# A change to a kernel

A Trainium2 kernel in raw Bass. Each change is traced through the code before it is run; then its result is given, and at the end why.

## The inputs

From the reference program:

~~~python
kernel_name = 'mk_xattn_seq_d1_seqx_r2_879c67'
_drawn_inputs = setup_inputs
def setup_inputs(seed: int=0):
    np.random.seed(seed)
    _w = jnp.asarray
    def _rec_inputs():
        import jax
        import jax.numpy as jnp
        _rk = jax.random.key(seed)
        x = 7.22e-05 + 1 * jax.random.normal(jax.random.fold_in(_rk, 1), (32, 256, 1024), jnp.float32)
        _lenS = 256 - jax.random.randint(jax.random.fold_in(_rk, 7), (32,), 0, max(1, 256 // 4) + 1, jnp.int32)
        _lenS2 = 256 - jax.random.randint(jax.random.fold_in(_rk, 8), (32,), 0, max(1, 256 // 4) + 1, jnp.int32)
        _ctx_2048P = jax.random.normal(jax.random.fold_in(_rk, 11), (32, 16, 1024), jnp.float32)
        _ctx_2048c = jax.random.dirichlet(jax.random.fold_in(_rk, 511), 0.3 * jnp.ones((16,), jnp.float32), (32, 256))
        _ctx_2048t = jnp.einsum('bsk,bkd->bsd', _ctx_2048c, _ctx_2048P)
        _ctx_2048t = _ctx_2048t * jax.lax.rsqrt(jnp.mean(jnp.square(_ctx_2048t)) + 1e-12) * 0.953939
        ctx_2048 = 4.13588e-05 + 0.999923 * (_ctx_2048t + 0.3 * jax.random.normal(jax.random.fold_in(_rk, 611), (32, 256, 1024), jnp.float32))
        return (x, ctx_2048)
    x, ctx_2048 = _rec_inputs()
    def _L0_xattn_setup():
        import jax, jax.numpy as jnp
        import numpy as np
        B, C, N = (8, 256, 1024)
        key = jax.random.key(seed)
        ks = jax.random.split(key, 7)
        s = 1.0 / np.sqrt(C)
        return {'x': jax.random.normal(ks[0], (B, C, N), dtype=jnp.float32), 'y': jax.random.normal(ks[1], (B, C, N), dtype=jnp.float32), 'w_qk': jax.random.normal(ks[2], (C, C), dtype=jnp.float32) * s, 'w_v': jax.random.normal(ks[3], (C, C), dtype=jnp.float32) * s, 'b_v': jax.random.normal(ks[4], (C,), dtype=jnp.float32) * s, 'w_t': jax.random.normal(ks[5], (C, C), dtype=jnp.float32) * s, 'b_t': jax.random.normal(ks[6], (C,), dtype=jnp.float32) * s}
    _L0_xattn_all = _L0_xattn_setup()
    _L0_xattn_in = {k: v for k, v in _L0_xattn_all.items() if k in ('w_qk', 'w_v', 'b_v', 'w_t', 'b_t')}
    del _L0_xattn_all
    return {'x': x, 'ctx_2048': ctx_2048, 'L0_xattn_w_qk': _L0_xattn_in['w_qk'], 'L0_xattn_w_v': _L0_xattn_in['w_v'], 'L0_xattn_b_v': _L0_xattn_in['b_v'], 'L0_xattn_w_t': _L0_xattn_in['w_t'], 'L0_xattn_b_t': _L0_xattn_in['b_t']}
def setup_inputs(seed=0):
    import zlib
    import numpy as np
    out = dict(_drawn_inputs(seed))
    spreads = {}
    factors = {}
    for name, (base, spread) in spreads.items():
        noise = np.random.default_rng([zlib.crc32(name.encode()), seed]).standard_normal(out[name].shape)
        drawn = base * np.exp(spread * noise) if base else spread * noise
        out[name] = jnp.asarray(drawn.astype(out[name].dtype))
    for name, factor in factors.items():
        out[name] = (out[name] * factor).astype(out[name].dtype)
    return out
~~~

## The kernel

This version passes the check below. Parts that the changes do not touch are left out, as marked.

~~~python
import concourse.bass as bass
from concourse import mybir
from concourse.alu_op_type import AluOpType as ALU
from contextlib import ExitStack
FP32 = mybir.dt.float32
FP32R = mybir.dt.float32r
ACT = mybir.ActivationFunctionType
AX = mybir.AxisListType
P = 128
Q = 32
BANK = 512
EPS = 1e-07
BIG = 3.0e38
WARM = 4
DMA = 16
Y_A11, Y_A12, Y_A22, Y_S1, Y_S2, Y_S3, Y_S4 = range(7)
B_11, B_N22, B_N21, B_T1, B_T2N, B_T4, B_T3 = range(7)
EV_S1, EV_U2, EV_U3, EV_S5 = range(4)
T_1, T_2N, T_4, T_3 = range(4)
def xattn_kernel(nc: bass.Bass, x: bass.AP, y: bass.AP, w_qk: bass.AP, w_v: bass.AP, b_v: bass.AP,
                 w_t_T: bass.AP, b_t: bass.AP, out: bass.AP):
    B, C, N = x.shape
    KT = C // P
    NT = N // P
    NP = NT // 2
    NH = N // BANK
# ... lines 27 to 32 left out
    with ctx:
        def sb(name, shape, dt=FP32):
            return ctx.enter_context(nc.sbuf_tensor(name, shape, dt))
        def sem(name):
            return ctx.enter_context(nc.semaphore(name))
        g_hi, g_lo = sb("g_hi", [P, KT, C], FP32R), sb("g_lo", [P, KT, C], FP32R)
        wtT_hi, wtT_lo = sb("wtT_hi", [P, KT, C], FP32R), sb("wtT_lo", [P, KT, C], FP32R)
        x_sb = [sb(f"x_sb{i}", [P, KT, N]) for i in range(2)]
        x_hi = [sb(f"x_hi{i}", [P, KT, N], FP32R) for i in range(2)]
        x_lo = [sb(f"x_lo{i}", [P, KT, N], FP32R) for i in range(2)]
        y_raw = sb("y_raw", [P, 8, BANK])
        y_hi, y_lo = sb("y_hi", [P, 7, BANK], FP32R), sb("y_lo", [P, 7, BANK], FP32R)
        gx_hi, gx_lo = sb("gx_hi", [P, 7, BANK], FP32R), sb("gx_lo", [P, 7, BANK], FP32R)
        neg_b11 = sb("neg_b11", [P, BANK])
        ev = sb("ev", [P, 4, BANK])
        t_raw = ev
# ... lines 49 to 52 left out
        colsum = sb("colsum", [P, N])
        turn_buf = sb("turn_buf", [P, N])
        res = sb("res", [P, KT, N])
        sb("gap_hnT", [P, 112])
        hnT_hi, hnT_lo = sb("hnT_hi", [P, KT, C], FP32R), sb("hnT_lo", [P, KT, C], FP32R)
        bv_sb, bt_sb = sb("bv_sb", [P, KT]), sb("bt_sb", [P, KT])
        eps_wb, bias, neg_bias = sb("eps_wb", [P, KT]), sb("bias", [P, KT]), sb("neg_bias", [P, KT])
# ... lines 60 to 63 left out
        wqk_sb = res[:, 0, 0:KT * C].rearrange("p (k c) -> p k c", k=KT)
        wv_sb = res[:, 0, KT * C:2 * KT * C].rearrange("p (k c) -> p k c", k=KT)
        wtT_sb = res[:, 1, 0:KT * C].rearrange("p (k c) -> p k c", k=KT)
        pv = ctx.enter_context(nc.psum_tensor("pv", [P, KT, N], FP32))
        row_a = ctx.enter_context(nc.psum_tensor("row_a", [P, N], FP32))
        row_b = ctx.enter_context(nc.psum_tensor("row_b", [P, N], FP32))
        left, right = slice(0, BANK), slice(BANK, N)
        bank_a, bank_e = row_a[:, left], row_a[:, right]
        bank_c, bank_b = row_b[:, left], row_b[:, right]
        wqk_in, weights_in, y_in = sem("wqk_in"), sem("weights_in"), sem("y_in")
        x_in = [sem(f"x_in{kt}") for kt in range(KT)]
        out_stored = [sem(f"out_stored{mt}") for mt in range(KT)]
        zeros_made, eps_made = sem("zeros_made"), sem("eps_made")
        setup_mm, setup_dve = sem("setup_mm"), sem("setup_dve")
        setup_y, g_split, t_lo_first = sem("setup_y"), sem("g_split"), sem("t_lo_first")
        a_hi_done, a_lo_done = sem("a_hi_done"), sem("a_lo_done")
        wtT_hi_done, wtT_lo_done, bias_in = sem("wtT_hi_done"), sem("wtT_lo_done"), sem("bias_in")
        g_done, z_done = sem("g_done"), sem("z_done")
        b_done, e_done, row_a_done, row_b_done = sem("b_done"), sem("e_done"), sem("row_a_done"), sem("row_b_done")
        pv_done, w_done = sem("pv_done"), sem("w_done")
        x_hi_done, y_hi_done, x_biased = sem("x_hi_done"), sem("y_hi_done"), sem("x_biased")
        neg_b11_made, gx_hi_done, t_hi_done = sem("neg_b11_made"), sem("gx_hi_done"), sem("t_hi_done")
        b_copied, e_copied = sem("b_copied"), sem("e_copied")
        exp_done, p_hi_done, z_hi_done = sem("exp_done"), sem("p_hi_done"), sem("z_hi_done")
        gx_lo_done, t_made = sem("gx_lo_done"), sem("t_made")
        max_done, inv_done = sem("max_done"), sem("inv_done")
        p_lo_done, z_lo_done, acc_done = sem("p_lo_done"), sem("z_lo_done"), sem("acc_done")
        turned, s_parted, s_gathered = sem("turned"), sem("s_parted"), sem("s_gathered")
        s_summed, s_inverted, s_shared = sem("s_summed"), sem("s_inverted"), sem("s_shared")
        s_spread = sem("s_spread")
# ... lines 94 to 104 stand in the diff
            with eng.Fori(0, (B - 4) // 2) as i:
                middle(2 * i + 2, 0)
                middle(2 * i + 3, 1)
            middle(B - 2, 0)
            last(B - 1)
        @block.sync
        def _(sp):
            def load_x(b, par, kt):
                sp.dma_start(x_sb[par][:, kt, :], x_dram[b][:, kt, :]).then_inc(x_in[kt], DMA)
            def load_y(b):
                sp.dma_start(y_raw[:, 0, :], y_dram[b][:, 0, BANK:N]).then_inc(y_in, DMA)
                sp.dma_start(y_raw[:, 2:4, :], y_dram[b][:, 1, :].rearrange("p (h n) -> p h n", h=NH)
                             ).then_inc(y_in, DMA)
                sp.dma_start(y_raw[:, 1, :], y_dram[b][:, 0, 0:BANK]).then_inc(y_in, DMA)
            def store(b, mt):
                sp.wait_ge(out_ready, KT * b + mt + 1)
                sp.dma_start(out_dram[b][:, mt, :], res[:, mt, :]).then_inc(out_stored[mt], DMA)
            def batch(b, par, first=False, last=False):
# ... lines 123 to 126 left out
                for t in range(KT):
                    if not first:
                        store(b - 1, t)
                    if not last:
                        load_x(b + 1, 1 - par, t)
            sp.dma_start(wqk_sb, by_channel(w_qk)).then_inc(wqk_in, DMA)
# ... lines 133 to 135 left out
            sp.dma_start(wtT_sb, by_channel(w_t_T)).then_inc(weights_in, DMA)
            sp.dma_start(wv_sb, by_channel(w_v)).then_inc(weights_in, DMA)
            with nc.allow_non_contiguous_dma(reason="256 biases, once"):
                sp.dma_start(bv_sb[:, :], b_v.rearrange("(k p) -> p k", p=P)).then_inc(bias_in, DMA)
                sp.dma_start(bt_sb[:, :], b_t.rearrange("(k p) -> p k", p=P)).then_inc(bias_in, DMA)
            run_batches(sp, lambda b: batch(b, 0, first=True), lambda b: batch(b, 1), batch,
                        lambda b: batch(b, 1, last=True))
            for q, mt, cols in ((3, 1, right), (0, 0, left), (2, 1, slice(0, C))):
                sp.wait_ge(last_out[q], 1)
                sp.dma_start(out_dram[B - 1][:, mt, cols], res[:, mt, cols]).then_inc(out_stored[mt], DMA)
            sp.wait_ge(out_stored[0], DMA * B)
            sp.wait_ge(out_stored[1], DMA * (B + 1))
            sp.wait_ge(last_stored, 2 * DMA)
        @block.gpsimd
        def _(pool):
            def x_low(b, par, kt):
                pool.wait_ge(x_hi_done, KT * b + kt + 1)
                nc.gpsimd.tensor_tensor(x_lo[par][:, kt, :], x_sb[par][:, kt, :],
                                        x_hi[par][:, kt, :].bitcast(FP32), ALU.subtract).then_inc(x_lo_done, 1)
            def y_sums(b):
                pool.wait_ge(y_in, 3 * DMA * (b + 1))
                nc.gpsimd.tensor_tensor(y_raw[:, 4, :], y_raw[:, 0, :], y_raw[:, 3, :], ALU.add).then_inc(summed, 1)
                nc.gpsimd.tensor_tensor(y_raw[:, 6, :], y_raw[:, 0, :], y_raw[:, 1, :], ALU.add).then_inc(summed, 1)
                pool.wait_ge(summed, 4 * b + 1)
                nc.gpsimd.tensor_tensor(y_raw[:, 5, :], y_raw[:, 4, :], y_raw[:, 1, :], ALU.add).then_inc(summed, 1)
                pool.wait_ge(summed, 4 * b + 3)
                nc.gpsimd.tensor_tensor(y_raw[:, 7, :], y_raw[:, 5, :], y_raw[:, 2, :], ALU.add).then_inc(summed, 1)
            def y_low(b, t, sums=False):
                of, cols = 3 if sums else 0, slice(t * P, (t + 1) * P)
                pool.wait_ge(y_hi_done, NP * b + t + 1)
                nc.gpsimd.tensor_tensor(y_lo[:, of:, cols], y_raw[:, 1 + of:8, cols], y_hi[:, of:, cols].bitcast(FP32),
                                        ALU.subtract).then_inc(y_lo_done, 1)
            def t_three(b):
                pool.wait_ge(t_made, 3 * b + 2)
                nc.gpsimd.tensor_tensor(t_raw[:, T_3, :], neg_b11[:, :], t_raw[:, T_2N, :],
                                        ALU.subtract).then_inc(t3_made, 1)
            def t_low(b, h, tiles=1):
                pool.wait_ge(t_hi_done, 2 * b + h + 1)
                nc.gpsimd.tensor_tensor(gx_lo[:, 3 + 2 * h:5 + 2 * h, :], t_raw[:, 2 * h:2 * h + 2, :],
                                        gx_hi[:, 3 + 2 * h:5 + 2 * h, :].bitcast(FP32),
                                        ALU.subtract).then_inc(t_lo_done, tiles)
            def batch(b, par, last=False):
                if not last:
                    y_sums(b + 1)
                    y_low(b + 1, 0)
                    for kt in range(KT):
                        x_low(b + 1, 1 - par, kt)
# ... lines 183 to 192 left out
            nc.gpsimd.tensor_tensor(y_lo[:, 0:3, 0:P], y_raw[:, 1:4, 0:P], y_hi[:, 0:3, 0:P].bitcast(FP32),
                                    ALU.subtract).then_inc(a_lo_done, 1)
            nc.gpsimd.tensor_tensor(y_raw[:, 7, :], y_raw[:, 5, :], y_raw[:, 2, :], ALU.add).then_inc(summed, 4)
# ... lines 196 to 200 left out
            pool.wait_ge(wtT_hi_done, 1)
            nc.gpsimd.tensor_tensor(wtT_lo[:, :, :], wtT_sb, wtT_hi[:, :, :].bitcast(FP32),
                                    ALU.subtract).then_inc(wtT_lo_done, 1)
            run_batches(pool, lambda b: batch(b, 0), lambda b: batch(b, 1), batch,
                        lambda b: batch(b, 1, last=True))
            for r in range(2):
                pool.wait_ge(last_scaled, r + 1)
# ... lines 208 to 213 stand in the diff
        @block.scalar
        def _(act):
            def x_high(b, par, kt, early=False):
                act.wait_ge(x_in[kt], DMA * (b + 1))
                if not early:
                    act.wait_ge(w_done, KT * (b - 1))
                nc.scalar.activation(x_hi[par][:, kt, :], x_sb[par][:, kt, :], ACT.Copy).then_inc(x_hi_done, 1)
            def x_bias(b, par, kt):
# ... lines 222 to 227 stand in the diff
                if not first:
                    act.wait_ge(row_b_done, NP * (b - 1) + t + 1)
                nc.scalar.activation(y_hi[:, of:, cols], y_raw[:, 1 + of:8, cols], ACT.Copy).then_inc(y_hi_done, 1)
            def gx_high(b, first=False):
                act.wait_ge(g_done, 4 * b + 1)
                if not first:
                    act.wait_ge(t3_made, b)
                nc.scalar.activation(neg_b11[:, :], row_b[:, left], ACT.Copy, scale=-1.0).then_inc(neg_b11_made, 1)
                nc.scalar.activation(gx_hi[:, B_11, :], row_b[:, left], ACT.Copy).then_inc(gx_hi_done, 1)
# ... lines 237 to 239 left out
                nc.scalar.activation(gx_hi[:, B_N22, :], row_a[:, left], ACT.Copy, scale=-1.0).then_inc(gx_hi_done, 1)
                act.wait_ge(g_done, 4 * b + 4)
                nc.scalar.activation(gx_hi[:, B_N21, :], row_a[:, right], ACT.Copy, scale=-1.0).then_inc(gx_hi_done, 1)
            def t_high(b, h):
# ... lines 244 to 246 left out
                nc.scalar.activation(gx_hi[:, 3 + 2 * h:5 + 2 * h, :], t_raw[:, 2 * h:2 * h + 2, :],
                                     ACT.Copy).then_inc(t_hi_done, 1)
            def z_high(b, h, first=False):
                act.wait_ge(z_done, 2 * b + h + 1)
                src = pv[:, h, :] if first else (row_b, row_a)[h][:, :]
                nc.scalar.activation(z_hi[:, h * NP:(h + 1) * NP, :],
                                     src.rearrange("p (t o) -> p t o", t=NP), ACT.Copy).then_inc(z_hi_done, 1)
            def copy_b(b, t, n, to, scale):
                act.wait_ge(b_done, 3 * (NP * b + t) + n + 1)
                nc.scalar.activation(ev[:, to, :], bank_b, ACT.Copy, scale=scale).then_inc(b_copied, 1)
# ... lines 257 to 259 left out
            def exponent(b, t, r):
                j = 2 * t + r
                act.wait_ge(max_done, NT * b + j + 1)
                nc.scalar.activation(p_sb[r][:, :], p_sb[r][:, :], ACT.Exp, scale=-1.0,
                                     bias=neg_max[:, j:j + 1], accum_out=row_sum[:, j:j + 1]).then_inc(exp_done, 1)
# ... lines 265 to 276 left out
            def pair(b, par, t, first=False, second=False, last=False):
                if t == 0 and first:
                    act.wait_ge(t_lo_first, 1)
# ... lines 280 to 282 left out
                if t == 0 and first:
                    nc.scalar.activation(wtT_hi[:, :, :], wtT_sb, ACT.Copy).then_inc(wtT_hi_done, 1)
# ... lines 285 to 305 left out
                if t >= 2 and not last:
                    x_high(b + 1, 1 - par, t - 2, early=first)
                copy_b(b, t, 2, EV_U3, 1.0)
                if t == 0 and first:
                    y_high(0, 3, first=True)
                if t == 2 and first:
                    y_high(1, 0)
# ... lines 313 to 318 stand in the diff
                    p_high(b, t, 0, first)
                if t == 2 and not last and not first:
                    y_high(b + 1, 1)
                if t == NP - 1 and last:
                    p_scaled(b, t, 0)
                if t == NP - 1:
# ... lines 325 to 327 left out
            def batch(b, par, first=False, last=False):
                for t in range(NP):
                    pair(b, par, t, first, last=last)
                if not last:
# ... lines 332 to 334 left out
                    if first:
                        act.wait_ge(setup_dve, 5)
# ... lines 337 to 343 left out
            act.wait_ge(y_in, 3 * DMA)
            nc.scalar.activation(y_hi[:, 0:3, 0:P], y_raw[:, 1:4, 0:P], ACT.Copy).then_inc(a_hi_done, 1)
            gx_high(0, first=True)
            y_high(0, 0, first=True, sums=True)
            t_high(0, 0)
            y_high(0, 1, first=True)
            t_high(0, 1)
# ... lines 351 to 360 stand in the diff
        @block.vector
        def _(dve):
            setup_steps = [0]
            def setup(ins):
                setup_steps[0] += 1
                ins.then_inc(setup_dve, 1)
                dve.wait_ge(setup_dve, setup_steps[0])
            def b_low(b, k, of, src, sign):
                dve.wait_ge(gx_hi_done, 3 * b + k + 1)
                hi = gx_hi[:, of, :].bitcast(FP32)
                if sign > 0:
                    nc.vector.tensor_tensor(gx_lo[:, of, :], src, hi, ALU.subtract).then_inc(gx_lo_done, 1)
                else:
                    nc.vector.scalar_tensor_tensor(out=gx_lo[:, of, :], in0=src, scalar=-1.0, in1=hi, op0=ALU.mult,
                                                   op1=ALU.subtract).then_inc(gx_lo_done, 1)
            h_ps = pv[:, 0, KT * C:2 * KT * C].rearrange("p (k c) -> p k c", k=KT)
            wb_ps = pv[:, 1, N - KT:N]
            def split_hnT():
                dve.wait_ge(setup_mm, KT + 1)
                setup(nc.vector.tensor_scalar(hnT_hi[:, :, :], h_ps, -1.0, None, ALU.mult))
                setup(nc.vector.scalar_tensor_tensor(out=hnT_lo[:, :, :], in0=h_ps, scalar=-1.0,
                                                     in1=hnT_hi[:, :, :].bitcast(FP32), op0=ALU.mult,
                                                     op1=ALU.subtract))
            def gx_parts(b, first=False):
                b_low(b, 0, B_11, row_b[:, left], 1)
                dve.wait_ge(neg_b11_made, b + 1)
                dve.wait_ge(g_done, 4 * b + 2)
                nc.vector.tensor_tensor(t_raw[:, T_1, :], row_b[:, right], neg_b11[:, :],
                                        ALU.add).then_inc(t_made, 1)
                dve.wait_ge(t_made, 3 * b + 1)
                dve.wait_ge(gx_hi_done, 3 * b + 2)
                nc.vector.tensor_tensor(t_raw[:, T_2N, :], t_raw[:, T_1, :], row_a[:, left],
                                        ALU.subtract).then_inc(t_made, 1)
                if first:
                    split_hnT()
                else:
                    b_low(b, 1, B_N22, row_a[:, left], -1)
                dve.wait_ge(t_made, 3 * b + 2)
                dve.wait_ge(gx_hi_done, 3 * b + 3)
                nc.vector.scalar_tensor_tensor(out=t_raw[:, T_4, :], in0=row_a[:, right], scalar=-1.0,
                                               in1=t_raw[:, T_2N, :], op0=ALU.mult,
                                               op1=ALU.subtract).then_inc(t_made, 1)
                b_low(b, 2, B_N21, row_a[:, right], -1)
                if first:
                    dve.wait_ge(t_hi_done, 1)
                    nc.vector.tensor_tensor(gx_lo[:, 3:5, :], t_raw[:, 0:2, :], gx_hi[:, 3:5, :].bitcast(FP32),
                                            ALU.subtract).then_inc(t_lo_first, 1)
                    b_low(b, 1, B_N22, row_a[:, left], -1)
            def z_low(b, h):
                dve.wait_ge(z_hi_done, 2 * b + h + 1)
                rows = slice(h * NP, (h + 1) * NP)
                src = (row_b, row_a)[h][:, :] if b > 0 else pv[:, h, :]
                nc.vector.tensor_tensor(z_lo[:, rows, :], src.rearrange("p (t o) -> p t o", t=NP),
                                        z_hi[:, rows, :].bitcast(FP32), ALU.subtract).then_inc(z_lo_done, 1)
            def energy_out(b, t, r):
                j = 2 * t + r
                if r == 0:
# ... lines 418 to 426 left out
                nc.vector.tensor_tensor_reduce(out=p_sb[r][:, :], in0=(row_a, row_b)[r][:, :],
                                               in1=ev[:, 2 * r:2 * r + 2, :].rearrange("p k n -> p (k n)"),
                                               scale=1.0, scalar=BIG, op0=ALU.add, op1=ALU.min,
# ... lines 430 to 434 left out
            def column_sum(b, t, r):
# ... lines 436 to 438 left out
                if j == 0:
                    nc.vector.tensor_scalar(colsum[:, :], p_sb[r][:, :], inv, None, ALU.mult).then_inc(acc_done, 1)
                else:
                    dve.wait_ge(acc_done, NT * b + j)
                    nc.vector.scalar_tensor_tensor(out=colsum[:, :], in0=p_sb[r][:, :], scalar=inv,
                                                   in1=colsum[:, :], op0=ALU.mult,
                                                   op1=ALU.add).then_inc(acc_done, 1)
            def p_low(b, t, r):
                j = 2 * t + r
                dve.wait_ge(p_hi_done, NT * b + j + 1)
                nc.vector.scalar_tensor_tensor(out=p_lo[r][:, :], in0=p_sb[r][:, :], scalar=row_inv[:, j:j + 1],
                                               in1=p_hi[r][:, :].bitcast(FP32), op0=ALU.mult,
                                               op1=ALU.subtract).then_inc(p_lo_done, 1)
            def move(to, of):
                return nc.vector.tensor_reduce(to, of.rearrange("p (t a) -> p t a", a=1), AX.X, ALU.add)
            def turn(b):
                dve.wait_ge(acc_done, NT * (b + 1))
                nc.vector.transpose(turn_buf[:, :].rearrange("p (t q) -> p t q", q=Q),
                                    colsum[:, :].rearrange("p (t q) -> p t q", q=Q)).then_inc(turned, 1)
                dve.wait_ge(turned, b + 1)
                nc.vector.tensor_reduce(s_part[:, 0, :], turn_buf[:, :].rearrange("p (t q) -> p t q", q=Q), AX.X,
                                        ALU.add).then_inc(s_parted, 1)
# ... lines 461 to 463 left out
            def col_inverse(b):
                dve.wait_ge(s_gathered, (P // Q - 1) * (b + 1))
                nc.vector.tensor_reduce(s_sum[0:Q, :], s_part[0:Q, :, :].rearrange("p q t -> p t q"), AX.X,
                                        ALU.add).then_inc(s_summed, 1)
# ... lines 468 to 473 left out
                nc.vector.transpose(turn_buf[:, :].rearrange("p (t q) -> p t q", q=Q),
                                    s_inv[:, :].rearrange("p (t a) -> p t a", a=1)
                                    .to_broadcast([P, N // Q, Q])).then_inc(s_spread, 1)
            def scale(b, mt):
                dve.wait_ge(s_spread, b + 1)
                dve.wait_ge(pv_done, NT * (b + 1))
                nc.vector.scalar_tensor_tensor(out=pv[:, mt, :], in0=pv[:, mt, :], scalar=eps_wb[:, mt:mt + 1],
                                               in1=turn_buf[:, :], op0=ALU.add,
                                               op1=ALU.mult).then_inc(scaled, 1)
            def finish(b, mt):
                dve.wait_ge(w_done, KT * b + mt + 1)
                dve.wait_ge(x_biased, KT * b + mt + 1)
                if b > 0:
                    dve.wait_ge(out_stored[mt], DMA * b)
# ... lines 488 to 509 stand in the diff
                if t == 0 and b == 0:
                    z_low(0, 0)
                row_inverse(b, t, 0)
                column_sum(b, t, 0)
                if t == 0 and b > 0:
                    finish(b - 1, 0)
# ... lines 516 to 519 left out
                if b == B - 1 and t == NP - 1:
# ... lines 521 to 523 left out
                if b < B - 1 or t < NP - 1:
                    p_low(b, t, 0)
                    p_low(b, t, 1)
            def batch(b):
                for t in range(NP):
                    pair(b, t)
                if b == B - 1:
# ... lines 531 to 540 left out
            for ct in range(KT):
                g_ps = pv[:, 0, ct * BANK:ct * BANK + C]
# ... lines 543 to 545 left out
                nc.vector.tensor_tensor(g_lo[:, ct, :], g_ps, g_hi[:, ct, :].bitcast(FP32),
                                        ALU.subtract).then_inc(g_split, 1)
            dve.wait_ge(x_hi_done, KT)
            nc.vector.tensor_tensor(x_lo[0][:, KT - 1, :], x_sb[0][:, KT - 1, :],
                                    x_hi[0][:, KT - 1, :].bitcast(FP32), ALU.subtract).then_inc(x_lo_done, 1)
            dve.wait_ge(y_in, 3 * DMA)
            nc.vector.tensor_tensor(y_raw[:, 4, :], y_raw[:, 0, :], y_raw[:, 3, :], ALU.add).then_inc(setup_y, 1)
            nc.vector.tensor_tensor(y_raw[:, 6, :], y_raw[:, 0, :], y_raw[:, 1, :], ALU.add).then_inc(setup_y, 1)
            dve.wait_ge(setup_y, 1)
            nc.vector.tensor_tensor(y_raw[:, 5, :], y_raw[:, 4, :], y_raw[:, 1, :], ALU.add).then_inc(setup_y, 1)
            gx_parts(0, first=True)
            dve.wait_ge(setup_mm, KT + 2)
            setup(nc.vector.tensor_tensor(bias[:, :], bt_sb[:, :], wb_ps, ALU.subtract))
            setup(nc.vector.tensor_scalar(neg_bias[:, :], bias[:, :], -1.0, None, ALU.mult))
            setup(nc.vector.tensor_scalar(eps_wb[:, :], wb_ps, EPS, None, ALU.mult))
# ... lines 561 to 578 stand in the diff
                return slice(h * BANK, (h + 1) * BANK)
            def rows_of(tile):
                return slice(tile * P, (tile + 1) * P)
            def product(dst, t, ya, gb, start):
                for n, (a, g) in enumerate(((y_hi, gx_hi), (y_hi, gx_lo), (y_lo, gx_hi))):
                    last = nc.tensor.matmul(dst, a[:, ya, rows_of(t)], g[:, gb, :], start=start and n == 0,
                                            stop=n == 2, skip_group_check=not start)
                return last
            def p1(b, t, first=False):
# ... lines 588 to 591 left out
                if t == 0:
                    pe.wait_ge(gx_lo_done, 3 * b + 1)
# ... lines 594 to 608 left out
            def p5(b, t, first=False):
                if t == 0 and first:
                    pe.wait_ge(t_lo_first, 1)
# ... lines 612 to 614 left out
            def p3(b, t):
                if t == 0:
                    pe.wait_ge(gx_lo_done, 3 * b + 3)
                pe.wait_ge(e_copied, NP * b + t + 1)
                return product(bank_e, t, Y_S4, B_N22, False)
            def p2(b, t):
                return product(bank_a, t, Y_A12, B_N21, True)
            def p4(b, t):
                product(bank_c, t, Y_A22, B_T4, True).then_inc(row_b_done, 1)
            g_blocks = ((0, 0, bank_c), (0, 1, bank_b), (1, 1, bank_a), (1, 0, bank_e))
            def g_block(par, k):
                half, h, dst = g_blocks[k]
                for kt in range(KT):
                    for n, (g, v) in enumerate(((g_hi, x_hi), (g_lo, x_hi), (g_hi, x_lo))):
                        last = nc.tensor.matmul(dst, g[:, kt, rows_of(half)], v[par][:, kt, cols_of(h)],
                                                start=(kt == 0 and n == 0), stop=(kt == KT - 1 and n == 2))
                last.then_inc(g_done, 1)
            def z_tile(par, h, i, dst):
                for kt in range(KT):
                    for n, (v, w) in enumerate(((x_hi, hnT_hi), (x_lo, hnT_hi), (x_hi, hnT_lo))):
                        if par + h + i + kt == 0 and n == 2:
                            pe.wait_ge(setup_dve, 2)
                        last = nc.tensor.matmul(dst[:, i * C:(i + 1) * C], v[par][:, kt, rows_of(h * NP + i)],
                                                w[:, kt, :], start=(kt == 0 and n == 0),
                                                stop=(kt == KT - 1 and n == 2))
                return last
            def z_half(par, h):
                for i in range(NP):
                    last = z_tile(par, h, i, (row_b, row_a)[h][:, :])
                last.then_inc(z_done, 1)
            def w_block(par, mt, h, apart=None, of=range(KT)):
                to = pv[:, mt, cols_of(h)] if apart is None else apart
                for kt in of:
                    for n, (w, v) in enumerate(((wtT_hi, x_hi), (wtT_lo, x_hi), (wtT_hi, x_lo))):
                        last = nc.tensor.matmul(to, w[:, kt, rows_of(mt)], v[par][:, kt, cols_of(h)],
                                                start=(apart is not None and kt + n == 0),
                                                stop=(kt == KT - 1 and n == 2), skip_group_check=apart is None)
                return last
            def w_half(b, par, k):
                mt, h = k // NH, k % NH
                if k == 0:
                    pe.wait_ge(wtT_lo_done, 1)
                if h == 0:
                    pe.wait_ge(scaled, KT * b + mt + 1)
                last = w_block(par, mt, h)
                if h == NH - 1:
                    last.then_inc(w_done, 1)
            def pv_pass(b, t, r, n, first=False):
# ... lines 663 to 666 left out
                for mt in range(KT):
                    if t + r + n == 0 and first:
                        pe.wait_ge(z_lo_done, mt + 1)
                    elif t + r + n == 0:
                        pe.wait_ge(out_ready, KT * (b - 1) + mt + 1)
                    for h in range(NH):
                        whole = t < NP - 1 or r + n < 3 or mt + h < 2
                        for cols in (cols_of(h),) if whole else (slice(BANK, BANK + C), slice(BANK + C, N)):
                            last = nc.tensor.matmul(pv[:, mt, cols], z[:, j, rows_of(mt)], p[r][:, cols],
                                                    start=(t + r + n == 0),
                                                    stop=(t == NP - 1 and r == 1 and n == 2 and
                                                          cols.stop == (h + 1) * BANK))
                if n == 2:
                    last.then_inc(pv_done, 1)
            def very_first_pair():
                pe.wait_ge(t_made, 1)
                p1(0, 0, first=True)
                pe.wait_ge(bias_in, 2 * DMA)
                for mt in range(KT):
                    for kt in range(KT):
                        last = nc.tensor.matmul(pv[:, 1, N - KT + mt:N - KT + mt + 1], wtT_sb[:, kt, rows_of(mt)],
                                                bv_sb[:, kt:kt + 1], start=(kt == 0), stop=(kt == KT - 1))
                last.then_inc(setup_mm, 1)
                pe.wait_ge(setup_dve, 1)
                for i in range(NP):
                    last = z_tile(0, 0, i, pv[:, 0, :])
                last.then_inc(z_done, 1)
                pe.wait_ge(gx_lo_done, 2)
                pe.wait_ge(y_lo_done, 1)
                p5(0, 0, first=True)
                p6(0, 0, first=True)
                pe.wait_ge(gx_lo_done, 3)
                p2(0, 0)
                z_tile(0, 1, 0, pv[:, 1, :])
                p7(0, 0)
                p3(0, 0).then_inc(row_a_done, 1)
                p4(0, 0)
                pe.wait_ge(setup_dve, 5)
                for i in range(1, NP):
                    last = z_tile(0, 1, i, pv[:, 1, :])
                last.then_inc(z_done, 1)
            def first_pair(b, par):
                p1(b, 0)
                w_half(b - 1, 1 - par, 0)
                p6(b, 0)
                p5(b, 0)
                p2(b, 0)
                p7(b, 0)
                p3(b, 0).then_inc(row_a_done, 1)
                p4(b, 0)
                for k in range(1, KT * NH):
                    w_half(b - 1, 1 - par, k)
# ... lines 719 to 734 left out
            def batch(b, par, first=False, last=False):
                if first:
                    very_first_pair()
                else:
                    first_pair(b, par)
                for t in range(1, NP):
                    next_pair(b, t, first)
                if not last:
                    pe.wait_ge(x_lo_done, KT * (b + 2))
# ... lines 744 to 746 left out
                if last:
# ... lines 748 to 751 left out
                    pe.wait_ge(max_done, NT * B)
                    for r in range(2):
# ... lines 754 to 756 left out
                        for mt in range(KT):
# ... lines 758 to 760 left out
                            if r == 1:
                                last_mm.then_inc(last_pv, 1)
                else:
# ... lines 764 to 766 left out
                    pe.wait_ge(gx_lo_done, 3 * (b + 2))
                    z_half(1 - par, 0)
                    z_half(1 - par, 1)
            pe.wait_ge(zeros_made, 1)
            for _ in range(WARM):
                nc.tensor.matmul(pv[:, 1, BANK:BANK + C], zeros[:, 0:P], zeros[:, :], start=True, stop=True)
            pe.wait_ge(wqk_in, DMA)
            for ct in range(KT):
                for kt in range(KT):
                    last = nc.tensor.matmul(pv[:, 0, ct * BANK:ct * BANK + C], wqk_sb[:, kt, rows_of(ct)],
                                            wqk_sb[:, kt, :], start=(kt == 0), stop=(kt == KT - 1))
                last.then_inc(setup_mm, 1)
            for kt in range(KT):
                pe.wait_ge(x_hi_done, kt + 1)
                for n, g in enumerate((g_hi, g_lo)):
                    pe.wait_ge(g_split, 2 * kt + n + 1)
                    for half, h, dst in g_blocks:
                        nc.tensor.matmul(dst, g[:, kt, rows_of(half)], x_hi[0][:, kt, cols_of(h)],
                                         start=(kt == 0 and n == 0), stop=False)
            pe.wait_ge(x_lo_done, KT)
            for half, h, dst in g_blocks:
                for kt in range(KT):
                    last = nc.tensor.matmul(dst, g_hi[:, kt, rows_of(half)], x_lo[0][:, kt, cols_of(h)],
                                            start=False, stop=(kt == KT - 1))
                last.then_inc(g_done, 1)
            pe.wait_ge(weights_in, 2 * DMA)
            for ct in range(KT):
                for kt in range(KT):
                    last = nc.tensor.matmul(pv[:, 0, KT * C + ct * C:KT * C + (ct + 1) * C], wv_sb[:, kt, rows_of(ct)],
                                            wtT_sb[:, kt, :], start=(kt == 0), stop=(kt == KT - 1))
            last.then_inc(setup_mm, 1)
# ... lines 798 to 806 stand in the diff
    from concourse.bass_utils import run_bass_kernel_spmd
    nc = bacc.Bacc("TRN2", target_bir_lowering=False, num_devices=1)
    given = {
        "x": x, "y": ctx_2048, "w_qk": L0_xattn_w_qk, "w_v": L0_xattn_w_v, "b_v": L0_xattn_b_v,
        "w_t_T": np.asarray(L0_xattn_w_t).T, "b_t": L0_xattn_b_t,
    }
# ... lines 813 to 821 left out
~~~

## The check

Each version is built for the chip and then run in the instruction-level simulator with its race detector on. The run must end, and the outputs must be finite and agree with the reference within bounds. A version can fail by a data race, a semaphore race, a deadlock, NaN or inf, wrong values, a read of memory that it has not written, or a refusal by the build. The simulator fills memory that was never written with NaN and refuses most reads of bytes that still belong to an earlier tile. The race detector takes semaphore waits and drains, with what follows from them, as order. Queue order serves between TensorE's matmuls and transposes, except in the row-tile case below; on another engine it does not order a compute instruction's write after an earlier compute instruction's read, whatever the distance. It also counts as data races, when nothing orders them, two engines on one PSUM bank and 32-partition quadrant, reads included; two matmuls from different row tiles of one tiling mode into one bank and quadrant; and two Pool instructions in which different Q7 cores both read or both write the same 16 partitions, the cores being counted from each operand's start partition. A wait on an engine's compute instruction covers its earlier compute instructions. Most reads of SBUF or PSUM bytes last written under another tensor's name are refused, padding included.

## Change 1, to the kernel above

~~~diff
--- before.py
+++ after.py
@@ -94,11 +94,14 @@
         scaled, out_ready = sem("scaled"), sem("out_ready")
         last_scaled, last_low, last_pv = sem("last_scaled"), sem("last_low"), sem("last_pv")
         w_apart, apart_added, last_bent = sem("w_apart"), sem("apart_added"), sem("last_bent")
+        apart_raised, apart_scaled = sem("apart_raised"), sem("apart_scaled")
         last_stored = sem("last_stored")
         last_out = [sem(f"last_out{q}") for q in range(4)]
         x_lo_done, y_lo_done = sem("x_lo_done"), sem("y_lo_done")
         summed, t3_made, t_lo_done = sem("summed"), sem("t3_made"), sem("t_lo_done")
         block = ctx.enter_context(nc.Block())
+        last_parts = ((0, left, pv[:, 0, left]), (0, right, pv[:, 0, right]),
+                      (1, slice(0, C), pv[:, 1, 0:C]), (1, slice(C, BANK), bank_a[:, 0:C]))
         def run_batches(eng, first, second, middle, last):
             first(0)
             second(1)
@@ -208,6 +211,9 @@
                 pool.wait_ge(p_hi_done, NT * B - 1 + r)
                 nc.gpsimd.tensor_tensor(p_lo[r][:, :], p_sb[r][:, :], p_hi[r][:, :].bitcast(FP32),
                                         ALU.subtract).then_inc(last_low, 1)
+            pool.wait_ge(apart_raised, 1)
+            nc.gpsimd.tensor_tensor(colsum[:, left], colsum[:, left], turn_buf[:, right],
+                                    ALU.mult).then_inc(apart_scaled, 1)
             pool.wait_ge(last_bent, 1)
             nc.gpsimd.tensor_tensor(res[:, 0, left], res[:, 0, left], x_sb[1][:, 0, left],
                                     ALU.add).then_inc(last_out[0], 1)
@@ -222,6 +228,10 @@
                 act.wait_ge(x_lo_done, KT * b + kt + 1)
                 nc.scalar.activation(x_sb[par][:, kt, :], x_sb[par][:, kt, :], ACT.Identity,
                                      bias=bias[:, kt:kt + 1]).then_inc(x_biased, 1)
+            def x_bias_last():
+                act.wait_ge(x_lo_done, KT * (B - 1) + 1)
+                nc.scalar.activation(x_sb[1][:, 0, right], x_sb[1][:, 0, right], ACT.Identity,
+                                     bias=bias[:, 0:1]).then_inc(x_biased, 1)
             def y_high(b, t, first=False, sums=False):
                 of, cols = 3 if sums else 0, slice(t * P, (t + 1) * P)
                 act.wait_ge(summed, 4 * (b + 1))
@@ -313,6 +323,8 @@
                     y_high(1, 1)
                 if t < 2 and not first and (t == 1 or not last):
                     x_bias(b, par, t)
+                if t == 0 and last:
+                    x_bias_last()
                 exponent(b, t, 0)
                 exponent(b, t, 1)
                 if t > 0 or not first:
@@ -351,10 +363,12 @@
             run_batches(act, lambda b: batch(b, 0, first=True), lambda b: batch(b, 1), batch,
                         lambda b: batch(b, 1, last=True))
             act.wait_ge(out_stored[0], DMA * (B - 1))
-            for h in range(NH):
-                cols = slice(h * BANK, (h + 1) * BANK)
-                act.wait_ge(w_done, KT * (B - 1) + h + 1)
-                nc.scalar.activation(res[:, 0, cols], pv[:, 0, cols], ACT.Relu, bias=bias[:, 0:1]).then_inc(last_bent, 1)
+            act.wait_ge(last_pv, 2)
+            act.wait_ge(s_spread, B)
+            nc.scalar.activation(colsum[:, left], pv[:, 1, right], ACT.Identity,
+                                 bias=eps_wb[:, 1:2]).then_inc(apart_raised, 1)
+            act.wait_ge(w_done, KT * (B - 1) + 1)
+            nc.scalar.activation(res[:, 0, left], pv[:, 0, left], ACT.Relu, bias=bias[:, 0:1]).then_inc(last_bent, 1)
             for q, n, mt, cols in ((1, 1, 0, right), (2, 2, 1, slice(C, BANK))):
                 act.wait_ge(last_out[q], n)
                 act.dma_start(out_dram[B - 1][:, mt, cols], res[:, mt, cols]).then_inc(last_stored, DMA)
@@ -488,22 +502,21 @@
                 nc.vector.scalar_tensor_tensor(out=res[:, mt, :], in0=pv[:, mt, :], scalar=neg_bias[:, mt:mt + 1],
                                                in1=x_sb[b % 2][:, mt, :], op0=ALU.max,
                                                op1=ALU.add).then_inc(out_ready, 1)
-            def scale_quarter(b, q):
-                mt, cols = q // NH, slice(q % NH * BANK, (q % NH + 1) * BANK)
+            def scale_part(b, mt, cols, to):
                 dve.wait_ge(s_spread, b + 1)
                 dve.wait_ge(last_pv, mt + 1)
-                nc.vector.scalar_tensor_tensor(out=pv[:, mt, cols] if q < 3 else colsum[:, left], in0=pv[:, mt, cols],
-                                               scalar=eps_wb[:, mt:mt + 1], in1=turn_buf[:, cols], op0=ALU.add,
-                                               op1=ALU.mult).then_inc(scaled, 1)
+                nc.vector.scalar_tensor_tensor(out=to, in0=pv[:, mt, cols], scalar=eps_wb[:, mt:mt + 1],
+                                               in1=turn_buf[:, cols], op0=ALU.add, op1=ALU.mult).then_inc(scaled, 1)
             def add_apart(b):
                 dve.wait_ge(w_apart, 1)
-                dve.wait_ge(scaled, KT * b + 4)
+                dve.wait_ge(apart_scaled, 1)
                 nc.vector.tensor_tensor(bank_c, bank_c, colsum[:, left], ALU.add).then_inc(apart_added, 1)
-            def finish_part(b, src, cols, done):
-                dve.wait_ge(x_biased, KT * b + 1)
-                dve.wait_ge(out_stored[1], DMA * b)
-                nc.vector.scalar_tensor_tensor(out=res[:, 1, cols], in0=src, scalar=neg_bias[:, 1:2],
-                                               in1=x_sb[b % 2][:, 1, cols], op0=ALU.max, op1=ALU.add).then_inc(done, 1)
+            def finish_part(b, mt, src, cols, done):
+                dve.wait_ge(x_biased, KT * b + mt + 1)
+                dve.wait_ge(out_stored[mt], DMA * b)
+                nc.vector.scalar_tensor_tensor(out=res[:, mt, cols], in0=src, scalar=neg_bias[:, mt:mt + 1],
+                                               in1=x_sb[b % 2][:, mt, cols], op0=ALU.max,
+                                               op1=ALU.add).then_inc(done, 1)
             def pair(b, t):
                 energy_out(b, t, 0)
                 energy_out(b, t, 1)
@@ -561,18 +574,17 @@
             dve.wait_ge(eps_made, 1)
             for b in range(B):
                 batch(b)
-            for q in range(KT * NH):
-                scale_quarter(B - 1, q)
+            for mt, cols, to in last_parts:
+                scale_part(B - 1, mt, cols, to)
             add_apart(B - 1)
             dve.wait_ge(apart_added, 1)
-            finish_part(B - 1, bank_c, right, last_out[3])
-            dve.wait_ge(last_bent, 2)
-            nc.vector.tensor_tensor(res[:, 0, right], res[:, 0, right], x_sb[1][:, 0, right],
-                                    ALU.add).then_inc(last_out[1], 1)
-            dve.wait_ge(w_done, KT * (B - 1) + 3)
+            finish_part(B - 1, 1, bank_c, right, last_out[3])
+            dve.wait_ge(w_done, KT * (B - 1) + 2)
+            finish_part(B - 1, 0, pv[:, 0, right], right, last_out[1])
             for h in range(NH):
-                cols = slice(h * C, (h + 1) * C)
-                finish_part(B - 1, pv[:, 1, cols], cols, last_out[2])
+                mt, cols, src = last_parts[NH + h]
+                dve.wait_ge(w_done, KT * (B - 1) + 3 + h)
+                finish_part(B - 1, mt, src, cols, last_out[2])
         @block.tensor
         def _(pe):
             def cols_of(h):
@@ -798,9 +810,13 @@
             run_batches(pe, lambda b: batch(b, 0, first=True), lambda b: batch(b, 1), batch,
                         lambda b: batch(b, 1, last=True))
             w_block(1, 1, 1, apart=bank_c, of=(1,)).then_inc(w_apart, 1)
-            for q in range(3):
-                pe.wait_ge(scaled, KT * (B - 1) + q + 1)
-                w_block(1, q // NH, q % NH).then_inc(w_done, 1)
+            for i, (mt, cols, dst) in enumerate(last_parts):
+                pe.wait_ge(scaled, KT * (B - 1) + max(i + 1, 4 * (i // NH)))
+                for kt in range(KT):
+                    for n, (w, v) in enumerate(((wtT_hi, x_hi), (wtT_lo, x_hi), (wtT_hi, x_lo))):
+                        last = nc.tensor.matmul(dst, w[:, kt, rows_of(mt)], v[1][:, kt, cols], start=False,
+                                                stop=(kt == KT - 1 and n == 2), skip_group_check=True)
+                last.then_inc(w_done, 1)
 def kernel(x, ctx_2048, L0_xattn_w_qk, L0_xattn_w_v, L0_xattn_b_v, L0_xattn_w_t, L0_xattn_b_t):
     import numpy as np
     import concourse.bacc as bacc
~~~

### Trace

1. Hunks in order.
 - Names: semaphores `apart_raised`, `apart_scaled`; table `last_parts` = (0, 0:512, pv0 left), (0, 512:1024, pv0 right), (1, 0:256, pv[:,1,0:256]), (1, 256:512, bank_a[:,0:256]).
 - Pool: `colsum[:, left]` times `turn_buf[:, right]`, before the `last_bent` wait.
 - ACT: `x_bias_last()` on x_sb[1][:,0,right], called at t == 0 of the last batch.
 - ACT tail: one raise of pv[:,1,right] into `colsum[:, left]`, and one Relu where there were two.
 - DVE: `scale_part`, `add_apart` on `apart_scaled`, `finish_part` with an `mt`, and the new tail.
 - PE tail: four parts, each incrementing `w_done`.

2. Shapes. B=32, C=256, N=1024, P=128, KT=2, NP=4, NH=2. Part 3 reads pv[:,1,256:512], adds `eps_wb[:,1:2]`, multiplies by turn_buf[:,256:512] and writes bank_a[:,0:256]: 256 columns on each side. It has one PSUM tensor input, an SBUF second input and an fp32 output. The matmul moves v[1][:,kt,256:512] into 256 columns. ACT raises 512 columns into 512, and Pool touches SBUF alone. Every operand is legal.

3. Does `scaled` count rightly? Batches 0..30 give 2 each, so the base is 62. DVE then reaches 63, 64, 65, 66. PE's waits use max(i+1, 4*(i//2)):
 - i=0: 63.
 - i=1: 64.
 - i=2: max(3,4), so 66.
 - i=3: 66.
 Parts 2 and 3 both read pv's mt=1 left bank. A PE write of part 2 at 65 could collide with DVE's read for part 3, but the wait at 66 holds it. At i=0, PE writes pv0 left while DVE may work in pv0 right, a different bank. At i=1, PE is in pv0 right while DVE is in pv1 left or bank_a. No bank is shared.

4. Is bank_a free when DVE writes part 3? The last printed users are `p2` by PE and the row_a read in `energy_out` by DVE. PE does `pe.wait_ge(max_done, NT * B)` before the final pv matmuls, whose end gives `last_pv`. DVE waits `last_pv` 2 before part 3. That semaphore path orders the write after its own earlier reads; DVE queue order is not relied on. The printed `w_apart` matmuls go to bank_c, in row_b. Lines 748-760 are partly left out; nothing printed puts bank_a to use there.

5. Do the part matmuls accumulate onto the DVE values? All use `start=False`. By the Trainium skill's PSUM page, engine writes leave has_written alone and a matmul without the first flag adds where the bit is set. bank_a was last opened by `product(bank_a, ..., True)` over all 512 columns, so its bits are set. The pv banks were opened by the whole-bank matmuls at t+r+n == 0 and only accumulated afterwards. All four parts add.

6. `w_block(... of=(1,))` has kt+n ≥ 1, so it never starts bank_c. Does stale content remain? The kt=0 share would sit in the left-out lines 754-756. This call is unchanged, and the new code changes neither bank_c's earlier writers nor its data. The bank_c path's new input is examined next.

7. The apart chain. ACT waits `last_pv` 2 and `s_spread` 32. The first puts the last mt=1 matmul behind it. The second puts `turn`'s read of colsum and the earlier column sums behind it, since a later DVE completion covers earlier ones. ACT then writes pv + eps_wb[:,1] into colsum left. Its only company could be DVE in pv[:,1,right], but `last_parts` has no such part. Pool waits `apart_raised`, through which the spread of turn_buf is also ordered, and multiplies by turn_buf[:,512:1024]. DVE waits `w_apart` and `apart_scaled`, then adds. The result is (pv + eps)*inverse + W x, as in the old fourth quarter. eps_wb was written in DVE's setup, far before `s_spread`.

8. Does Pool's in-place product clash with another Pool instruction? All operands start at partition 0, so each core keeps its own 16 partitions; the preceding instruction writes p_lo. This closes.

9. x_biased. Batches 0..30 give 62. In batch 31, t=0 runs `x_bias_last` to reach 63, and t=1 runs `x_bias(b, par, 1)` to reach 64. `finish_part` with mt=0 waits 63 and with mt=1 waits 64. `finish(30, mt)` still waits 61 and 62. x_sb[1] is right for b=31, which is odd. The call waits x_lo_done 63, which is kt=0 of batch 31; that follows Pool's read, which followed ACT's x_hi read. So the in-place write has no open reader.

10. Is x biased twice or not at all? The left half of mt=0 takes Relu(pv + bias) + raw x, and `x_bias_last` touches only the right. The right half takes max(pv, -bias) + (x + bias), which is the same value. Pool's late read of x_sb[1][:,0,left] is disjoint from the ACT write.

11. w_done base: 31 batches at 2 each give 62, and PE then makes 63..66. ACT's Relu waits 63 and reads pv0 left while PE may be in pv0 right. DVE waits 64 for pv0 right. It waits 65 for pv[:,1,0:256] while PE may write bank_a, another bank, and waits 66 for bank_a. All reads follow their writer.

12. Stores. `last_out[3]` is for mt 1 right, and `last_out[1]` now comes from finish_part on res[:,0,right]. `last_out[2]` gets 1 for 0:256 (SP stores it) and 2 for 256:512 (ACT stores it). `last_out[0]` comes from Pool. SP's totals: out_stored[0] is 31+1 DMAs against 16*32; out_stored[1] is 31+2 against 16*33; last_stored is two.

13. Can the new DVE wait on out_stored[0] at 496 be met by the wrong increment? The 32nd store needs `last_out[0]`, then `last_bent`, and before that ACT's own wait for 496. The value is therefore reached before that store is issued. For out_stored[1], the q=3 store follows a finish_part that already waited 496. Both close, and res is free of the batch-30 stores before it is written.

14. Cycle check. ACT's raise needs PE's `last_pv` and DVE's spread, neither of which needs the tail. Pool needs ACT's raise, then the Relu, which needs w_done 63, which needs `scaled` 63. DVE issues all four scales before `add_apart`. PE needs only the scales. The removed `last_bent` 2 wait has no remaining user. No cycle.

15. The riskiest new access is DVE's write of bank_a with PE accumulating there and in pv's mt=1 left bank. It is closed by `last_pv` 2 after `max_done`, and by the `scaled` 66 wait on both parts. No fault was found in the printed lines; a pass is forecast, with a small reserve for the unprinted lines near PE's last batch.

Verdict before the run: it passes the check (chance of passing: 90 in 100).

### Result

The version passed the check. It also gave the right result on a Trainium2 chip.

## Why change 1 passed

A near version failed with a data race:

~~~text
PsumBankConflict: PSUM bank conflict (core 0): PE WRITE(pv) and the earlier DVE READ(pv) both use PSUM bank 2, partitions 0-31, and nothing orders them: the earlier instruction is DVE instruction #2029 and engine PE is only synchronized with DVE instructions through #2028.
[cut]
~~~

From that version to this one (the hunks that bear on the fault; 6 others are left out):

~~~diff
--- before.py
+++ after.py
@@ -799,5 +812,5 @@
             w_block(1, 1, 1, apart=bank_c, of=(1,)).then_inc(w_apart, 1)
             for i, (mt, cols, dst) in enumerate(last_parts):
-                pe.wait_ge(scaled, KT * (B - 1) + i + 1)
+                pe.wait_ge(scaled, KT * (B - 1) + max(i + 1, 4 * (i // NH)))
                 for kt in range(KT):
                     for n, (w, v) in enumerate(((wtT_hi, x_hi), (wtT_lo, x_hi), (wtT_hi, x_lo))):
~~~

The tightest place is PE's third tail part. `last_parts` puts part 2 (`pv[:, 1, 0:C]`) in pv's mt = 1 left bank. DVE's fourth scale reads `pv[:, mt, cols]` for columns 256:512 of that same bank, although it writes bank_a. With B = 32 the `scaled` base is 62, so `max(i + 1, 4 * (i // NH))` gives waits 63, 64, 66, 66. At i = 2 PE therefore starts only after the fourth scale has finished. The first two parts write pv banks that no remaining scale touches.

The near version waited for `KT * (B - 1) + i + 1`, which is 65 at i = 2: the third scale only. Its message reports a PE write against a DVE read in PSUM bank 2 of pv, with PE synchronized through #2028 and the read being #2029. That is exactly one increment short. The pair is likely part 2's matmul and the fourth scale, since the message names no source line.

The deciding rule is the check's, and the PSUM page of the Trainium skill agrees: two engines on one bank and quadrant collide, even at disjoint columns. Chip collision by the near version: not run.

The trace in hindsight. The forecast was right. Step 3 decided it: it computed the wait of 66 and said a write "at 65 could collide", which the near version's message bears out. Step 9's "Batches 0..30 give 62" rests partly on left-out lines, because the printed `x_bias` condition excludes the first batch and yields 60 for batches 1 to 30. Steps 4 and 6 also lean on left-out lines, for bank_a's last users and for bank_c's kt = 0 share. The pass settles these doubts for the simulator, and the correct chip result supports the values.

To carry over. When an accumulator bank is split into column parts handed between engines, check that the first writer waits for every other engine's access to any column of that bank, including a read whose result goes to another bank.
